# A change to a kernel

A Trainium2 kernel in raw Bass for eight cores. Each change is traced through the code before it is run; then its result is given, and at the end why.

## The inputs

From the reference program:

~~~python
kernel_name = 'mk_adaln_attn_ffn_d1_seqx_r8_202c52'
~~~

The reference program's inputs, by name, type and shape, before any split over the cores:

~~~text
x: float32 [32, 32, 256]
cond_2048: float32 [32, 256]
L0_cond_W_emb: float32 [256, 512]
L0_cond_b_emb: float32 [512]
L0_cond_g_norm: float32 [256]
L0_cond_W_qkv: float32 [256, 768]
L0_cond_g_q: float32 [16]
L0_cond_g_k: float32 [16]
L0_cond_W_out: float32 [256, 256]
L0_attn_w_qkv: float32 [768, 256]
L0_attn_b_qkv: float32 [768]
L0_attn_w_out: float32 [256, 256]
L0_attn_b_out: float32 [256]
L0_cond2_ada_w: float32 [256, 1536]
L0_cond2_ada_b: float32 [1536]
L0_cond2_qkv_w: float32 [256, 6144]
L0_cond2_qkv_b: float32 [6144]
L0_cond2_out_w: float32 [2048, 256]
L0_cond2_out_b: float32 [256]
L0_cond2_ffn_w1: float32 [256, 1024]
L0_cond2_ffn_b1: float32 [1024]
L0_cond2_ffn_w2: float32 [1024, 256]
L0_cond2_ffn_b2: float32 [256]
L0_ffn_w_gate_up: float32 [1408, 256]
L0_ffn_w_down: float32 [256, 704]
L0_ffn_norm_weight: float32 [256]
~~~

## The kernel

This version passes the check below. Parts that the changes do not touch are left out, as marked.

~~~python
from contextlib import ExitStack
import numpy as np
import concourse.bass as bass
from concourse import mybir
F32 = mybir.dt.float32
BF16 = mybir.dt.bfloat16
ALU = mybir.AluOpType
ACT = mybir.ActivationFunctionType
AX = mybir.AxisListType
CORES = 8
P = 128
NB, T, D = 32, 32, 256
B = NB // CORES
N = B * T
KD = D // P
H = 16
HD = D // H
QUAD = 32
NQ = P // QUAD
DH = 128
HG = 4
NG = H // HG
FF = 1024
KF = FF // P
F = 704
FH = F // 2
KB = (F + P - 1) // P
ROUND = 12582912.0
NEG = -1e30
LEAST = 1e-5
WARM_SET, EPS_SET, ONES_SET, ROUND_SET = 1, 3, 4, 5
VW = HD + 1
PACK1 = {"xT": KD * N, "cond": KD * B, "b_emb": 2 * KD, "g_norm": KD, "gq": 1, "gk": 1, "even": 1, "odd": 1,
         "b_qk2": 2 * KD, "b_out": KD}
ROWS = {"ada_b": 6 * D, "out_b": D, "ffn_b2": D, "norm_w": D}
PACK3 = {"qkv_b": 3 * H, "ffn_b1": KF}
ADA = 512
NA = 6 * D // ADA
def columns(pack):
    at, first = {}, 0
    for name, n in pack.items():
        at[name] = (first, first + n)
        first += n
    return at, first
AT1, N1 = columns(PACK1)
ATR, NR = columns(ROWS)
AT3, N3 = columns(PACK3)
SHAPES = {
# ... lines 49 to 53 left out
def build(nc, a, out):
    with ExitStack() as ctx:
        def sb(name, shape, dt=F32):
            return ctx.enter_context(nc.sbuf_tensor(name, shape, dt))
        sems = {}
        def sem(name):
            if name not in sems:
                sems[name] = ctx.enter_context(nc.semaphore(name))
            return sems[name]
        pack1, pack3 = sb("pack1", [P, N1]), sb("pack3", [P, N3])
        rows, b_v2 = sb("rows", [P, NR]), sb("b_v2", [1, D])
        def part(tile, at, name, k=None):
            t = tile[:, at[name][0]:at[name][1]]
            return t if k is None else t.rearrange("p (k n) -> p k n", k=k)
        xT, cond = part(pack1, AT1, "xT", KD), part(pack1, AT1, "cond", KD)
        b_emb, g_norm, gq, gk = (part(pack1, AT1, n) for n in ("b_emb", "g_norm", "gq", "gk"))
# ... lines 70 to 98 left out
        on, oT, o2T = sb("on", [P, D]), sb("oT", [P, KD, N]), sb("o2T", [P, KD, N])
# ... lines 100 to 124 left out
        qkv2_room = w_qkv2[:, :, :, :].rearrange("p c k n -> p (c k n)")
        rg, hid = qkv2_room[:, 0:F], qkv2_room[:, F:2 * F + 1]
        quant_used = KD * 2 * F + KB * D
        hq = quant_room[:, quant_used:quant_used + KB * P]
        hqT = quant_room[:, quant_used + KB * P:quant_used + 2 * KB * P].rearrange("p (k n) -> p k n", k=KB)
        ps = ctx.enter_context(nc.psum_tensor("ps", [P, 8, 512], F32))
        def bank(n, *shape, cols=512):
            t = ps[:, n, 0:cols]
            if len(shape) == 2:
                t = t.rearrange("p (a b) -> p a b", a=shape[0])
            if len(shape) == 3:
                t = t.rearrange("p (a b c) -> p a b c", a=shape[0], b=shape[1])
            return t
# ... lines 138 to 146 left out
        FOLD_BANKS = (2, 3)
# ... lines 148 to 153 left out
        def aT_by(g, h):
            return ps[:, 0 if g == NG - 1 and h >= HG // 2 else 7, h * N:(h + 1) * N]
        HF_BANKS = (0, 1, 2, 3, 6, 7)
        hf_ps, y4_ps = [bank(HF_BANKS[m % 6], cols=N) for m in range(KF)], [bank(4, cols=P), bank(5, cols=P)]
        xqT_ps = bank(5, cols=KD * N // 2).bitcast(BF16)
        gu_ps = [bank(c, cols=FH) for c in range(4)]
        HB = KB // 2
        hqT_ps = [bank(b, cols=HB * N // 2).bitcast(BF16).rearrange("p (k n) -> p k n", k=HB) for b in (6, 4)]
        down_ps = [bank(7, cols=P), bank(5, cols=P)]
        COLS = [slice(c * P, (c + 1) * P) for c in range(D // P)]
        def by_seq(t):
            return t.rearrange("p k (b t) -> p k b t", t=T)
        def heads(t, d=HD):
            return t.rearrange("p (h d) -> p h d", d=d)
# ... lines 168 to 196 left out
        def loaded(engine, name):
            engine.wait_ge(sem(name), 16)
        block = ctx.enter_context(nc.Block())
        @block.sync
        def _(sp):
            for name, dst, src in loads:
                sp.dma_start(dst, src).then_inc(sem(name), 16)
            sp.wait_ge(sem("result"), 1)
            sp.dma_start(out[:, COLS[0]], res[:, COLS[0]]).then_inc(sem("stored"), 16)
            sp.wait_ge(sem("stored"), 2 * 16)
        @block.gpsimd
        def _(pool):
            G = nc.gpsimd
# ... lines 210 to 256 left out
            for k in range(KD):
                G.tensor_scalar(xT[:, k, :], xT[:, k, :], b_out[:, k:k + 1], None, ALU.add).then_inc(sem("x_biased"), 1)
            loaded(pool, "in_rows")
            pool.wait_ge(sem("shift1_raw"), 1)
            G.tensor_tensor(shift1, shift1, ada_b[:, 0:D], ALU.add).then_inc(sem("mod_kept_shift1"), 1)
            G.tensor_scalar(nw[:, :], norm_w, 1.0, None, ALU.mult).then_inc(sem("nw_kept"), 1)
            pool.wait_ge(sem("mod_kept1"), 1)
            G.tensor_tensor(xg[:, :], gate1, out_b, ALU.mult).then_inc(sem("gate1_b"), 1)
# ... lines 265 to 275 left out
        def _(pe):
            mm, tr = nc.tensor.matmul, nc.tensor.transpose
            def accumulate(dst, pairs):
                for k, (w, m) in enumerate(pairs):
                    last = mm(dst, w, m, start=(k == 0), stop=(k == len(pairs) - 1))
                return last
            def keep_warm(n, b):
                for _ in range(n):
                    mm(ps[:, b, :], warm[:, :], warm[:, :].unsqueeze(1).broadcast_to([P, 4, P]), start=True, stop=True)
# ... lines 285 to 290 left out
            pe.wait_ge(sem("cond_spread"), 1)
            for c, name in enumerate(("in_w_scale", "in_w_shift")):
                loaded(pe, name)
                for m in range(KD):
# ... lines 295 to 315 left out
            def sum_queries():
                pe.wait_ge(sem("q_squared"), 1)
                for m in range(KD):
                    last = mm(qsum_ps[:, :, m, :], qsq[:, m, :], blk[:, 0:P:HD].rearrange("p (g r) -> p g r", r=2), start=True, stop=True)
                last.then_inc(sem("qsum_made"), 1)
            def ada(c, first, end):
                loaded(pe, f"in_ada{c}")
                for q in range(first, end, 2 if (end - first) % 2 == 0 else 1):
                    n = 2 * P if (end - first) % 2 == 0 else P
                    cols = slice(q * P, q * P + n)
                    dst = gate2_ps if c == 2 and q >= 2 else ada_ps[c][:, cols]
                    last = accumulate(dst, [(cond_rep[:, k, :], ada_w[:, c, k, cols]) for k in range(KD)])
                return last
            def fold(rr):
                accumulate(bank(FOLD_BANKS[rr], cols=D), [(w1_fold[:, k, rr * P:(rr + 1) * P], w_qkv2[:, K1, k, :]) for k in range(KD)]
                           ).then_inc(sem("fold_made"), 1)
            def scores(l):
                for half in range(2):
                    for b in range(B):
                        for k in range(KD):
                            for g in range(half * NQ // 2, (half + 1) * NQ // 2):
                                pair, seq = slice(g * QUAD, (g + 1) * QUAD), slice(b * T, (b + 1) * T)
                                last = mm(sc_ps[seq, g, k * 2 * T:(k + 1) * 2 * T], qT[pair, k, seq],
                                          kT2[pair, k, b, :, :].rearrange("p r t -> p (r t)"),
                                          start=(l == 1), stop=(l == 1 or k == KD - 1))
                    last.then_inc(sem(f"scores{l}"), 1)
                    if l == 1 and half == 0:
                        sum_queries()
            def head_out(l):
                pe.wait_ge(sem(f"vblk_made{l}"), B)
                pe.wait_ge(sem("vblk_set"), 2 * B)
                for n, t in enumerate((0, 2, 1, 3)):
                    if n % 2 == 0:
                        pe.wait_ge(sem(f"pT_made{l}"), n // 2 + 1)
                    for r in range(NQ):
                        h = NQ * t + r
                        k, g, e = h // 8, (h % 8) // 2, h % 2
                        last = mm(o_by[r * QUAD:(r + 1) * QUAD, t // 2 * B:(t // 2 + 1) * B, t % 2, :], pT[:, g * 4 + k * 2 + e, :],
                              vblk[l - 1][:, h, :, :], start=True, stop=True)
                last.then_inc(sem(f"o_made{l}"), 1)
# ... lines 356 to 404 left out
            def feature_major(n):
                for k in range(KD):
                    pe.wait_ge(sem(f"xmod_made{n}"), k + 1)
                    tr(xmT_ps[n][k], xmod[:, k * P:(k + 1) * P], ident[:, :]).then_inc(sem(f"xmT_made{n}"), 1)
            def project(g, c, dst, made):
                for h in range(HG):
                    last = accumulate(dst[:, h * N:(h + 1) * N],
                                      [(w_qkv[g][:, k, c, h * DH:(h + 1) * DH], xmT[:, k, :]) for k in range(KD)])
                last.then_inc(sem(made), 1)
# ... lines 414 to 430 left out
            def project_v(g):
                if g:
                    pe.wait_ge(sem("vh_kept"), g)
                else:
                    pe.wait_ge(sem("x1_kept"), 1)
                if g == 2:
                    pe.wait_ge(sem("wmean_made"), 1)
                accumulate(vh_ps, [(xmT[:, k, :], w_qkv[g][:, k, 2, :]) for k in range(KD)]).then_inc(sem("vh_made"), 1)
            def head_scores(g):
                pe.wait_ge(sem("kh_kept"), g + 1)
                pe.wait_ge(sem("qh_kept"), g + 1)
                if g:
                    pe.wait_ge(sem("hshifted"), g)
                for h in range(HG):
                    for b in range(B):
                        seq = slice(b * T, (b + 1) * T)
                        last = mm(hsc_ps[seq, h * T:(h + 1) * T], qh[g % 2][:, h, seq], kh[g % 2][:, h, seq],
                                  start=True, stop=True)
                last.then_inc(sem("hscores"), 1)
            def attend(g):
                pe.wait_ge(sem("vh_kept"), g + 1)
                pe.wait_ge(sem("hpT_made"), g + 1)
                if g:
                    pe.wait_ge(sem("aT_kept"), g)
                for h in range(HG):
                    last = mm(aT_by(g, h), vh[g % 2][:, h * DH:(h + 1) * DH], hpT[:, h, :], start=True, stop=True)
                    if g == NG - 1 and h == HG // 2 - 1:
                        last.then_inc(sem("aT_made"), 1)
                last.then_inc(sem("aT_made"), 1)
            def project_out(g):
                loaded(pe, f"in_w_out{2 * g // NG}")
                pe.wait_ge(sem("aT_kept"), g + 1)
                if g < NG - 1:
                    for h in range(HG):
                        n = g * HG + h
                        last = mm(y3_ps, aT[g % 2][:, h, :], w_out[:, n, :], start=(n == 0), stop=(n == H - HG - 1))
                    if g == NG - 2:
                        last.then_inc(sem("y3_made"), 1)
                    return
                for c in range(2):
                    for h in range(HG):
                        if c == 0 and h == HG // 2:
                            pe.wait_ge(sem("aT_kept"), g + 2)
                        last = mm(y3_last[c], aT[g % 2][:, h, :], w_out[:, g * HG + h, COLS[c]], start=(h == 0), stop=(h == HG - 1))
                    last.then_inc(sem("y3_last_made"), 1)
            ada(1, 2, 4).then_inc(sem("mod_made1"), 1)
            ada(2, 0, 1)
            def sizes_spread(j):
                pe.wait_ge(sem("wsum_made"), (2, 3)[j])
                if j == 0:
                    pe.wait_ge(sem("vh_kept"), 2)
                else:
                    pe.wait_ge(sem("qh_kept"), NG)
                cols = (slice(0, 2), slice(2, 3))[j]
                mm(wsum_ps[j], ones[:, :], wsum[:, cols], start=True, stop=True).then_inc(sem("wsum_spread"), 1)
            feature_major(1)
            ada(2, 1, 2).then_inc(sem("mod_made_scale2"), 1)
            project_qk(0)
            project_v(0)
            head_scores(0)
            for g in range(1, NG):
                if g == 2:
                    sizes_spread(0)
                project_qk(g)
                attend(g - 1)
                if g < NG - 1:
                    project_v(g)
                    head_scores(g)
                else:
                    head_scores(g)
                    project_v(g)
                project_out(g - 1)
            attend(NG - 1)
            project_out(NG - 1)
            ada(2, 2, 4).then_inc(sem("mod_made_gate2"), 1)
            sizes_spread(1)
            keep_warm(6, 7)
            feature_major(2)
            loaded(pe, "in_w_ff1")
            def forward(m, k):
                return mm(hf_ps[m], w_ff1[:, k, m * P:(m + 1) * P], xmT[:, k, :], start=(k == 0), stop=(k == KD - 1))
            pe.wait_ge(sem("xmT_kept2_0"), 1)
            forward(0, 0)
            forward(1, 0)
            pe.wait_ge(sem("xmT_kept2_1"), 1)
            for m in range(KF):
                if HF_BANKS[m % 6] == 3:
                    pe.wait_ge(sem("wmean_made"), 2)
                if HF_BANKS[m % 6] == 6:
                    pe.wait_ge(sem("mod_kept_gate2"), 1)
                if m >= len(HF_BANKS):
                    pe.wait_ge(sem("hT_kept"), m - len(HF_BANKS) + 1)
                if m >= 2:
                    forward(m, 0)
                forward(m, 1).then_inc(sem("hf_made"), 1)
            loaded(pe, "in_w_ff2")
            for c in range(2):
                for m in range(KF):
                    pe.wait_ge(sem("hT_kept"), m + 1)
                    last = mm(y4_ps[c], hT[:, m, :], w_ff2[:, m, COLS[c]], start=(m == 0), stop=(m == KF - 1))
                last.then_inc(sem("y4_made"), 1)
            keep_warm(9, 7)
            pe.wait_ge(sem("xq_made"), 1)
            for k in range(KD):
                last = tr(xqT_ps[:, k * N:(k + 1) * N], xq[:, k * P:(k + 1) * P], identb[:, :])
            last.then_inc(sem("xqT_made"), 1)
            pe.wait_ge(sem("wq_made"), 3)
            pe.wait_ge(sem("xqT_kept"), 1)
            for c in (0, 2, 1, 3):
                accumulate(gu_ps[c], [(xqT[:, k, :], wguq[:, k, c * FH:(c + 1) * FH]) for k in range(KD)]
                           ).then_inc(sem("gu_made"), 1)
            keep_warm(12, 7)
            pe.wait_ge(sem("zeros_set"), 2)
            for j in range(2):
                pe.wait_ge(sem("hq_made"), j + 1)
                for k in range(HB):
                    last = tr(hqT_ps[j][:, k, :], hq[:, (j * HB + k) * P:(j * HB + k + 1) * P], identb[:, :])
                last.then_inc(sem("hqT_made"), 1)
            for j in range(2):
                pe.wait_ge(sem("hqT_kept"), j + 1)
                for c in range(2):
                    for k in range(j * HB, (j + 1) * HB):
                        last = mm(down_ps[c], hqT[:, k, :], wdnq[:, k, COLS[c]], start=(k == 0), stop=(k == KB - 1))
                    if j == 1:
                        last.then_inc(sem("down_made"), 1)
        @block.scalar
        def _(act):
            f = nc.scalar.activation
            nc.scalar.preload_act_table_set("natural_log_exp_and_others")
            logs = []
            def inverse_root(dst, src, n, eps, made):
                logs.append(made)
                f(dst, src, ACT.Ln, bias=eps[:, :], scale=1.0 / n).then_inc(sem("logs_made"), 1)
                act.wait_ge(sem("logs_made"), len(logs))
                f(dst, dst, ACT.Exp, scale=-0.5).then_inc(sem(made), 1)
            act.wait_ge(sem("consts_set"), EPS_SET)
            loaded(act, "in_pack1")
            f(xsq[:, :, :], xT, ACT.Square).then_inc(sem("xsq_made"), 1)
            def fill_values(l, first, end):
                act.wait_ge(sem(f"v_made{l}"), 1)
                act.wait_ge(sem("vblk_zeroed"), 2)
                for b in range(first, end):
                    seq = slice(b * T, (b + 1) * T)
                    f(vblk[l - 1][seq, :, b, 0:HD], heads(v_ps[l - 1][seq, :]), ACT.Copy).then_inc(sem(f"vblk_made{l}"), 1)
            act.wait_ge(sem("ss_made"), 1)
            inverse_root(rstd0[:, :], ss_ps, D, eps6, "rstd0_made")
            for m in range(KD):
                act.wait_ge(sem("kT_made1"), m + 1)
                f(ksq[:, m, :], kT_ps[:, m, :], ACT.Square).then_inc(sem("k_squared"), 1)
            act.wait_ge(sem("ksum_made"), 2)
            inverse_root(kr[:, :, :], ksum_ps, HD, eps6, "kr_made")
            act.wait_ge(sem("qT_made1"), 1)
            f(qT[:, :, :], qT_ps, ACT.Copy).then_inc(sem("qT_kept1"), 1)
            act.wait_ge(sem("qT_kept1"), 1)
            f(qsq[:, :, :], qT[:, :, :], ACT.Square).then_inc(sem("q_squared"), 1)
            fill_values(1, 0, 2)
            act.wait_ge(sem("qsum_made"), 1)
            inverse_root(qr[:, :], qsum_ps.rearrange("p g k r -> p (g k r)"), HD, eps6, "qr_made")
            fill_values(1, 2, B)
            def exponentials(l, j, scale):
                if l == 1:
                    act.wait_ge(sem(f"scaled1_{j}"), 1)
                else:
                    act.wait_ge(sem("shifted2"), j + 1)
                half = slice(j * H // 2, (j + 1) * H // 2)
                f(pr[:, half, :], sc[:, half, :], ACT.Exp, scale=scale).then_inc(sem(f"exp{l}"), 1)
            def keep_fold(rr):
                act.wait_ge(sem("fold_made"), rr + 1)
                f(w_fold[:, rr, :], bank(FOLD_BANKS[rr], cols=D), ACT.Copy).then_inc(sem("fold_kept"), 1)
            for j in range(2):
                exponentials(1, j, 1.0)
            for rr in range(KD):
                keep_fold(rr)
            act.wait_ge(sem("shift1_made"), 1)
            f(shift1, ada_ps[0][:, 0:D], ACT.Copy).then_inc(sem("shift1_raw"), 1)
            act.wait_ge(sem("o2T_made"), 1)
            f(o2T[:, :, :], o2T_ps, ACT.Copy).then_inc(sem("o2T_kept"), 1)
            for k in range(KD):
                act.wait_ge(sem("q2T_made"), k + 1)
                last = f(qT[:, k, :], q2T_ps[k], ACT.Identity, bias=b_qk2[:, k:k + 1])
            last.then_inc(sem("qT_kept2"), 1)
            for j in range(2):
                exponentials(2, j, HD ** -0.5)
                fill_values(2, j, 2 * j + 1)
            def weight_size(j, w):
                f(sizes_room[j], w, ACT.Abs, accum_out=wsum[:, j:j + 1]).then_inc(sem("wsum_made"), 1)
            act.wait_ge(sem("mv1"), 1)
            inverse_root(rstd[:, 0:1], mv[:, 1:2], 1, eps6, "rstd1_made")
            act.wait_ge(sem("xm_made1"), 1)
            act.wait_ge(sem("xmT_made1"), 1)
            f(xmT[:, 0, :], xmT_ps[1][0], ACT.Copy).then_inc(sem("xmT_kept1_0"), 1)
            f(x1[:, :].rearrange("p (c n) -> p c n", c=2), y2_all, ACT.Copy).then_inc(sem("x1_kept"), 1)
            def keep_k(g):
                loaded(act, "in_pack3")
                if g >= 2:
                    act.wait_ge(sem("hscores"), g - 1)
                act.wait_ge(sem("kh_made"), g + 1)
                for h in range(HG):
                    n = H + g * HG + h
                    last = f(kh[g % 2][:, h, :], kh_ps[g % 2][:, h * N:(h + 1) * N], ACT.Identity, bias=qkv_b[:, n:n + 1])
                last.then_inc(sem("kh_kept"), 1)
            def keep_v(g):
                act.wait_ge(sem("vh_made"), g + 1)
                if g >= 2:
                    act.wait_ge(sem("aT_made"), g - 1)
                f(vh[g % 2][:, :], vh_ps, ACT.Copy).then_inc(sem("vh_kept"), 1)
            def head_exp(g):
                act.wait_ge(sem("hshifted"), g + 1)
                if g:
                    act.wait_ge(sem("hpT_made"), g)
                f(hpr[:, :, :], hsc[:, :, :], ACT.Exp, scale=DH ** -0.5).then_inc(sem("hexp"), 1)
            for g in range(NG):
                keep_k(g)
                if g == 1:
                    loaded(act, "in_wgu")
                    for k in range(KD):
                        weight_size(k, wgu[:, k, :])
                if g == 2:
                    loaded(act, "in_wdn")
                    weight_size(KD, wdn[:, :, :])
                if g < NG - 1:
                    keep_v(g)
                    head_exp(g)
                else:
                    head_exp(g)
                    keep_v(g)
            act.wait_ge(sem("mv2"), 1)
            inverse_root(rstd[:, 1:2], mv[:, 1:2], 1, eps6, "rstd2_made")
            nc.scalar.preload_act_table_set("gelu_and_others")
            for m in range(KF):
                act.wait_ge(sem("hf_made"), m + 1)
                f(hT[:, m, :], hf_ps[m], ACT.Gelu, bias=ffn_b1[:, m:m + 1]).then_inc(sem("hT_kept"), 1)
            nc.scalar.preload_act_table_set("sqrt_and_others")
            act.wait_ge(sem("xc_made"), 1)
            f(squares[:, COLS[0]], xc[:, COLS[0]], ACT.Square, accum_out=q8[:, 8:9]).then_inc(sem("ss3_made"), 1)
            act.wait_ge(sem("xc_made"), 2)
            f(squares[:, COLS[1]], xc[:, COLS[1]], ACT.Square, accum_out=q8[:, 0:1]).then_inc(sem("ss3_made"), 1)
            act.wait_ge(sem("ss3_made"), 2)
            act.wait_ge(sem("ss3_eps"), 1)
            f(q8[:, 0:1], q8[:, 0:1], ACT.Sqrt, bias=q8[:, 9:10], scale=LEAST ** 2 / D).then_inc(sem("std3_made"), 1)
            for j in range(2):
                act.wait_ge(sem("gu_made"), 2 * j + 1)
                f(rg[:, j * FH:(j + 1) * FH], gu_ps[j], ACT.Relu).then_inc(sem("relu_made"), 1)
            act.wait_ge(sem("relu_made"), 2)
            f(rg[:, FH:F], rg[:, FH:F], ACT.Square).then_inc(sem("relu_squared"), 1)
            act.wait_ge(sem("consts_set"), ROUND_SET)
            act.wait_ge(sem("hinv_made"), 1)
            f(hid[:, HB * P:F], hid[:, HB * P:F], ACT.Identity, bias=round_to[:, :], scale=q8[:, 3:4]).then_inc(sem("h_scaled1"), 1)
            act.wait_ge(sem("result"), 2)
            act.dma_start(out[:, COLS[1]], res[:, COLS[1]]).then_inc(sem("stored"), 16)
        @block.vector
        def _(dve):
            V = nc.vector
            at = {}
            def mark(name, step):
                at[name] = at["steps"] = at.get("steps", 0) + 1
            loaded(dve, "in_pack1")
            mark("gqk_made", V.tensor_tensor(kscale[:, 2:3], gq, gk, ALU.mult).then_inc(sem("vector_steps"), 1))
            V.tensor_scalar(bk2[:, 0, :], b_qk2[:, KD:2 * KD], even, None, ALU.mult)
            mark("bk2_made", V.tensor_scalar(bk2[:, 1, :], b_qk2[:, KD:2 * KD], odd, None, ALU.mult).then_inc(sem("vector_steps"), 1))
            dve.wait_ge(sem("vector_steps"), at["gqk_made"])
            V.tensor_scalar(kscale[:, 0:1], kscale[:, 2:3], even, HD ** -0.5, ALU.mult, ALU.mult)
            V.tensor_scalar(kscale[:, 1:2], kscale[:, 2:3], odd, HD ** -0.5, ALU.mult, ALU.mult).then_inc(sem("kscale_made"), 1)
            mark("b_scale_made", V.tensor_scalar(b_scale[:, :], b_emb[:, 0:KD], 1.0, None, ALU.add).then_inc(sem("vector_steps"), 1))
            dve.wait_ge(sem("rstd0_made"), 1)
            for k in range(KD):
                mark(f"xn_rms{k}", V.scalar_tensor_tensor(xn[:, k, :], xT[:, k, :], g_norm[:, k:k + 1], rstd0[:, :], ALU.mult, ALU.mult
                                                          ).then_inc(sem("vector_steps"), 1))
            dve.wait_ge(sem("mod1_made"), 1)
            for k in range(KD):
                dve.wait_ge(sem("vector_steps"), at[f"xn_rms{k}"])
                mark(f"xn_scaled{k}", V.scalar_tensor_tensor(xn[:, k, :], mod_ps[0][:, k, :], b_scale[:, k:k + 1], xn[:, k, :], ALU.add, ALU.mult
                                                             ).then_inc(sem("vector_steps"), 1))
            dve.wait_ge(sem("mod1_made"), 2)
            for k in range(KD):
                dve.wait_ge(sem("vector_steps"), at[f"xn_scaled{k}"])
                V.scalar_tensor_tensor(xn[:, k, :], mod_ps[1][:, k, :], b_emb[:, KD + k:KD + k + 1], xn[:, k, :], ALU.add, ALU.add
                                       ).then_inc(sem("xn_made"), 1)
            dve.wait_ge(sem("kscale_made"), 1)
            dve.wait_ge(sem("kr_made"), 1)
            for e in range(2):
                V.scalar_tensor_tensor(kT2[:, :, :, e, :], kT_ps.rearrange("p k (b t) -> p k b t", t=T), kscale[:, e:e + 1],
                                       by_seq(kr[:, :, :]), ALU.mult, ALU.mult).then_inc(sem("kT_kept1"), 1)
            def softmax(l):
                s = sc_ps.rearrange("p g (h t) -> p g h t", t=T)
                HALF = NQ // 2
                if l == 2:
                    dve.wait_ge(sem("exp1"), 2)
                for j in range(2):
                    hs = slice(j * H // 2, (j + 1) * H // 2)
                    dve.wait_ge(sem(f"scores{l}"), j + 1)
                    mark(f"max{l}", V.tensor_reduce(hmax[:, hs], s[:, j * HALF:(j + 1) * HALF], AX.X, ALU.max).then_inc(sem("vector_steps"), 1))
                    dve.wait_ge(sem("vector_steps"), at[f"max{l}"])
                    V.tensor_tensor(sc[:, hs, :].rearrange("p (g h) t -> p g h t", g=HALF), s[:, j * HALF:(j + 1) * HALF],
                                    hmax[:, hs].rearrange("p (g h) -> p g h", g=HALF).unsqueeze(3).broadcast_to([P, HALF, H // NQ, T]),
                                    ALU.subtract).then_inc(sem(f"shifted{l}"), 1)
                    if l == 1 and j == 1:
                        dve.wait_ge(sem("shifted1"), 2)
                        dve.wait_ge(sem("qr_made"), 1)
                        V.tensor_tensor(sc[:, hs, :], sc[:, hs, :], qr[:, hs].unsqueeze(2).broadcast_to([P, H // 2, T]), ALU.mult
                                        ).then_inc(sem("scaled1_1"), 1)
                for j in range(2):
                    hs = slice(j * H // 2, (j + 1) * H // 2)
                    dve.wait_ge(sem(f"exp{l}"), j + 1)
                    V.transpose(pT[:, hs, :].rearrange("p h t -> p (h t)"), pr[:, hs, :].rearrange("p h t -> p (h t)")
                                ).then_inc(sem(f"pT_made{l}"), 1)
                    if l == 2 and j == 0:
                        dve.wait_ge(sem("v_made2"), 1)
                        seq = slice((B - 1) * T, B * T)
                        V.tensor_copy(vblk[1][seq, :, B - 1, 0:HD], heads(v_ps[1][seq, :])).then_inc(sem("vblk_made2"), 1)
            def normalise(l):
                dve.wait_ge(sem(f"o_made{l}"), 1)
                mark(f"rinv_made{l}", V.reciprocal(rinv[:, :].rearrange("p (m s) -> p m s", s=2), o_by[:, :, :, HD]).then_inc(sem("vector_steps"), 1))
                dve.wait_ge(sem("vector_steps"), at[f"rinv_made{l}"])
                V.tensor_tensor(on[:, :].rearrange("p (m s d) -> p m s d", s=2, d=HD), o_by[:, :, :, 0:HD],
                                rinv[:, :].rearrange("p (m s) -> p m s", s=2).unsqueeze(3).broadcast_to([P, KD * B, 2, HD]), ALU.mult
                                ).then_inc(sem("on_made"), 1)
                dve.wait_ge(sem("on_made"), l)
                V.transpose(oT[:, :, :].rearrange("p k n -> p (k n)"), on[:, :]).then_inc(sem(f"oT_kept{l}"), 1)
            def keep_mod(cols, src, name):
                loaded(dve, "in_rows")
                dve.wait_ge(sem(f"mod_made{name}"), 1)
                V.tensor_tensor(mod[:, cols], src, ada_b[:, cols], ALU.add).then_inc(sem(f"mod_kept{name}"), 1)
            def keep_scale(scale, cols, src, made, name):
                loaded(dve, "in_rows")
                dve.wait_ge(sem(made), 1)
                mark(name, V.scalar_tensor_tensor(scale, src, 1.0, ada_b[:, cols], ALU.add, ALU.add).then_inc(sem("vector_steps"), 1))
            softmax(1)
            normalise(1)
            dve.wait_ge(sem("vector_steps"), at["bk2_made"])
# ... lines 761 to 769 left out
            def layer_norm(n, src, scale, shift):
                dve.wait_ge(sem("vector_steps"), at[f"stats{n}"])
                V.bn_aggr(mv[:, :], stats[:, :]).then_inc(sem(f"mv{n}"), 1)
                dve.wait_ge(sem(f"mv{n}"), 1)
                V.scalar_tensor_tensor(xm[:, :].rearrange("p (c n) -> p c n", c=2), src, mv[:, 0:1], scale.rearrange("p (c n) -> p c n", c=2),
                                       ALU.subtract, ALU.mult).then_inc(sem(f"xm_made{n}"), 1)
                dve.wait_ge(sem(f"xm_made{n}"), 1)
                dve.wait_ge(sem(f"rstd{n}_made"), 1)
                for cols in COLS:
                    V.scalar_tensor_tensor(xmod[:, cols], xm[:, cols], rstd[:, n - 1:n], shift[:, cols], ALU.mult, ALU.add
                                           ).then_inc(sem(f"xmod_made{n}"), 1)
            def keep_xmT(n, k):
                dve.wait_ge(sem(f"xmT_made{n}"), k + 1)
                V.tensor_copy(xmT[:, k, :], xmT_ps[n][k]).then_inc(sem(f"xmT_kept{n}_{k}"), 1)
# ... lines 784 to 786 left out
            dve.wait_ge(sem("vector_steps"), at["scale1_made"])
# ... lines 788 to 792 left out
            def keep_q(g):
                loaded(dve, "in_pack3")
                dve.wait_ge(sem("qh_made"), g + 1)
                if g >= 2:
                    dve.wait_ge(sem("hscores"), g - 1)
                V.tensor_tensor(qh[g % 2][:, :, :], qh_ps[g % 2].rearrange("p (h n) -> p h n", n=N),
                                qkv_b[:, g * HG:(g + 1) * HG].unsqueeze(2).broadcast_to([P, HG, N]), ALU.add
                                ).then_inc(sem("qh_kept"), 1)
            def soft_heads(g):
                s = hsc_ps.rearrange("p (h t) -> p h t", t=T)
                def by_head(t):
                    return t[:, :].unsqueeze(2).broadcast_to([P, HG, T])
                dve.wait_ge(sem("hscores"), g + 1)
                mark("hmax", V.tensor_reduce(hm[:, :], s, AX.X, ALU.max).then_inc(sem("vector_steps"), 1))
                dve.wait_ge(sem("vector_steps"), at["hmax"])
                if g:
# ... lines 809 to 812 left out
                dve.wait_ge(sem("vector_steps"), at["hsum"])
                mark("hinv", V.reciprocal(hi[:, :], hi[:, :]).then_inc(sem("vector_steps"), 1))
                dve.wait_ge(sem("vector_steps"), at["hinv"])
                mark("hprob", V.tensor_tensor(hpr[:, :, :], hpr[:, :, :], by_head(hi), ALU.mult).then_inc(sem("vector_steps"), 1))
                dve.wait_ge(sem("vector_steps"), at["hprob"])
# ... lines 818 to 825 left out
            def keep_a(g):
                parts = 2 if g == NG - 1 else 1
                n = HG // parts
                for j in range(parts):
                    dve.wait_ge(sem("aT_made"), g + 1 + j)
                    hs, first = slice(j * n, (j + 1) * n), 2 * H + g * HG + j * n
                    V.tensor_tensor(aT[g % 2][:, hs, :], ps[:, 0 if j else 7, j * n * N:(j + 1) * n * N].rearrange("p (h n) -> p h n", n=N),
                                    qkv_b[:, first:first + n].unsqueeze(2).broadcast_to([P, n, N]), ALU.add
                                    ).then_inc(sem("aT_kept"), 1)
            def unit(j):
                dve.wait_ge(sem("wsum_spread"), j + 1)
                if j == 0:
                    mark("wgu_sum0", V.tensor_copy(wstat[:, 2:3], wsum_ps[0][:, 0:1]).then_inc(sem("vector_steps"), 1))
                    dve.wait_ge(sem("vector_steps"), at["wgu_sum0"])
                    mark("wgu_sum", V.tensor_tensor(wstat[:, 0:1], wsum_ps[0][:, 1:2], wstat[:, 2:3], ALU.add).then_inc(sem("vector_steps"), 1))
                    dve.wait_ge(sem("vector_steps"), at["wgu_sum"])
                    V.tensor_scalar(wstat[:, 0:1], wstat[:, 0:1], 1.0 / (2 * F * D), 1e-5, ALU.mult, ALU.max).then_inc(sem("wmean_made"), 1)
                else:
                    V.tensor_scalar(wstat[:, 1:2], wsum_ps[1], 1.0 / (F * D), 1e-5, ALU.mult, ALU.max).then_inc(sem("wmean_made"), 1)
                dve.wait_ge(sem("wmean_made"), j + 1)
                mark("wscale_made", V.reciprocal(wstat[:, 2 + j:3 + j], wstat[:, j:j + 1]).then_inc(sem("vector_steps"), 1))
                mark("wstep_made", V.tensor_scalar(wstat[:, 4 + j:5 + j], wstat[:, j:j + 1], (LEAST, 1.0)[j] / 127.0, None, ALU.mult).then_inc(sem("vector_steps"), 1))
                dve.wait_ge(sem("vector_steps"), at["wscale_made"])
            PIECES = [(wgu[:, 0, :], wguq[:, 0, :], 0), (wgu[:, 1, :], wguq[:, 1, :], 0), (wdn[:, :, :], wdnq, 1)]
            def quantise(piece, step):
                w, wq, j = PIECES[piece]
                if step == 0:
                    mark(f"w_rounded{piece}", V.tensor_scalar(w, w, wstat[:, 2 + j:3 + j], ROUND, ALU.mult, ALU.add
                                                              ).then_inc(sem("vector_steps"), 1))
                if step == 1:
                    dve.wait_ge(sem("vector_steps"), at[f"w_rounded{piece}"])
                    mark(f"w_capped{piece}", V.tensor_scalar(wq, w, ROUND, 1.0, ALU.subtract, ALU.min
                                                             ).then_inc(sem("vector_steps"), 1))
                if step == 2:
                    dve.wait_ge(sem("vector_steps"), at[f"w_capped{piece}"])
                    V.tensor_scalar(wq, wq, -1.0, None, ALU.max).then_inc(sem("wq_made"), 1)
            keep_q(0)
            soft_heads(0)
            for g in range(1, NG):
                if g == 2:
                    unit(0)
                    quantise(0, 0)
                if g == 3:
                    for step in range(3):
                        quantise(1, step)
                keep_q(g)
                keep_a(g - 1)
                if g == 2:
                    quantise(0, 1)
                    quantise(0, 2)
                soft_heads(g)
            dve.wait_ge(sem("y3_made"), 1)
            dve.wait_ge(sem("mod_kept1"), 1)
            dve.wait_ge(sem("vector_steps"), at["scale2_made"])
            mark("y3_gated", V.tensor_tensor(y_gated[:, :], y3_ps, gate1, ALU.mult).then_inc(sem("vector_steps"), 1))
            keep_a(NG - 1)
            dve.wait_ge(sem("vector_steps"), at["y3_gated"])
            dve.wait_ge(sem("xg_biased"), 1)
            mark("xg_most", V.tensor_tensor(xg[:, :], xg[:, :], y_gated[:, :], ALU.add).then_inc(sem("vector_steps"), 1))
            def gated(y_ps, made, gate, dst, name):
                for c in range(2):
                    dve.wait_ge(sem(made), c + 1)
                    mark(f"{name}_gated{c}", V.tensor_tensor(y_gated[:, COLS[c]], y_ps[c], gate[:, COLS[c]], ALU.mult).then_inc(sem("vector_steps"), 1))
                    dve.wait_ge(sem("vector_steps"), at[f"{name}_gated{c}"])
                    V.tensor_tensor(dst[:, COLS[c]], dst[:, COLS[c]], y_gated[:, COLS[c]], ALU.add).then_inc(sem(f"{name}_made"), 1)
                    yield c
            dve.wait_ge(sem("vector_steps"), at["xg_most"])
            for c in gated(y3_last, "y3_last_made", gate1, xg, "xg"):
                dve.wait_ge(sem("xg_made"), c + 1)
                mark("stats2", V.bn_stats(stats[:, 6 * c:6 * c + 6], xg[:, COLS[c]]).then_inc(sem("vector_steps"), 1))
            layer_norm(2, xg[:, :].rearrange("p (c n) -> p c n", c=2), scale2, shift2)
            for k in range(KD):
                keep_xmT(2, k)
            keep_mod(slice(2 * ADA + D, 3 * ADA), gate2_ps, "_gate2")
            unit(1)
            for step in range(3):
                quantise(2, step)
            dve.wait_ge(sem("mod_kept_gate2"), 1)
            S_STD, S_ZMAX, S_MAX, S_INV, S_RSTD, S_STEP, S_CUBE, S_LEAST, S_HALF, S_EPS = range(10)
            col = [q8[:, j:j + 1] for j in range(10)]
            dve.wait_ge(sem("xc_biased"), 1)
            dve.wait_ge(sem("nw_kept"), 1)
            for c in gated(y4_ps, "y4_made", gate2, xc, "xc"):
                dve.wait_ge(sem("xc_made"), c + 1)
                mark("z_made", V.tensor_tensor(z[:, COLS[c]], xc[:, COLS[c]], nw[:, COLS[c]], ALU.mult).then_inc(sem("vector_steps"), 1))
                dve.wait_ge(sem("vector_steps"), at["z_made"])
                mark("zmax_made", V.tensor_reduce(hmax2[:, c:c + 1], z[:, COLS[c]], AX.X, ALU.max, apply_absolute_value=True).then_inc(sem("vector_steps"), 1))
                if c == 0:
                    dve.wait_ge(sem("ss3_made"), 1)
                    V.tensor_scalar(col[S_EPS], col[S_HALF], LEAST ** 2 / D, 1e-5 * LEAST ** 2, ALU.mult, ALU.add).then_inc(sem("ss3_eps"), 1)
            dve.wait_ge(sem("vector_steps"), at["zmax_made"])
            dve.wait_ge(sem("std3_made"), 1)
            mark("xmax_made", V.tensor_scalar(col[S_MAX], hmax2[:, 0:1], hmax2[:, 1:2], col[S_STD], ALU.max, ALU.max).then_inc(sem("vector_steps"), 1))
            dve.wait_ge(sem("vector_steps"), at["xmax_made"])
            mark("xinv_made", V.reciprocal(col[S_INV], col[S_MAX]).then_inc(sem("vector_steps"), 1))
            dve.wait_ge(sem("vector_steps"), at["xinv_made"])
            mark("x_scaled", V.tensor_scalar(z[:, :], z[:, :], col[S_INV], 127.0, ALU.mult, ALU.mult).then_inc(sem("vector_steps"), 1))
            dve.wait_ge(sem("vector_steps"), at["x_scaled"])
            V.tensor_scalar(xq[:, :], z[:, :], ROUND, ROUND, ALU.add, ALU.subtract).then_inc(sem("xq_made"), 1)
            mark("rstd_made", V.reciprocal(col[S_RSTD], col[S_STD]).then_inc(sem("vector_steps"), 1))
            dve.wait_ge(sem("vector_steps"), at["rstd_made"])
            dve.wait_ge(sem("vector_steps"), at["wstep_made"])
            mark("xstep_made", V.tensor_scalar(col[S_STEP], col[S_MAX], col[S_RSTD], wstat[:, 4:5], ALU.mult, ALU.mult).then_inc(sem("vector_steps"), 1))
            dve.wait_ge(sem("xqT_made"), 1)
            V.tensor_scalar(xqT[:, :, :].rearrange("p k n -> p (k n)"), xqT_ps, -128.0, 127.0, ALU.max, ALU.min).then_inc(sem("xqT_kept"), 1)
            dve.wait_ge(sem("vector_steps"), at["xstep_made"])
            mark("xstep3_made", V.tensor_scalar(col[S_CUBE], col[S_STEP], col[S_STEP], col[S_STEP], ALU.mult, ALU.mult).then_inc(sem("vector_steps"), 1))
            dve.wait_ge(sem("vector_steps"), at["xstep3_made"])
            mark("cube_inv", V.reciprocal(col[S_LEAST], col[S_CUBE]).then_inc(sem("vector_steps"), 1))
            dve.wait_ge(sem("vector_steps"), at["cube_inv"])
            mark("least_made", V.tensor_scalar(hid[:, F:F + 1], col[S_LEAST], 1e-5, None, ALU.mult).then_inc(sem("vector_steps"), 1))
            first, second = slice(0, FH), slice(FH, F)
            dve.wait_ge(sem("gu_made"), 2)
            dve.wait_ge(sem("relu_made"), 1)
            mark("up_gated", V.tensor_tensor(hid[:, first], gu_ps[2], rg[:, first], ALU.mult).then_inc(sem("vector_steps"), 1))
            dve.wait_ge(sem("vector_steps"), at["up_gated"])
            mark("hid_made0", V.tensor_tensor(hid[:, first], hid[:, first], rg[:, first], ALU.mult).then_inc(sem("vector_steps"), 1))
            dve.wait_ge(sem("gu_made"), 4)
            dve.wait_ge(sem("relu_squared"), 1)
            mark("hid_made1", V.tensor_tensor(hid[:, second], gu_ps[3], rg[:, second], ALU.mult).then_inc(sem("vector_steps"), 1))
            dve.wait_ge(sem("vector_steps"), at["hid_made0"])
            dve.wait_ge(sem("vector_steps"), at["hid_made1"])
            dve.wait_ge(sem("vector_steps"), at["least_made"])
            mark("hmax_made", V.tensor_reduce(hmax2[:, 0:1], hid[:, 0:F + 1], AX.X, ALU.max, apply_absolute_value=True).then_inc(sem("vector_steps"), 1))
            dve.wait_ge(sem("vector_steps"), at["hmax_made"])
            mark("hpart_made", V.tensor_scalar(col[S_MAX], hmax2[:, 0:1], 1.0 / 127.0, None, ALU.mult).then_inc(sem("vector_steps"), 1))
            dve.wait_ge(sem("vector_steps"), at["hpart_made"])
            V.reciprocal(col[S_INV], col[S_MAX]).then_inc(sem("hinv_made"), 1)
            dve.wait_ge(sem("hinv_made"), 1)
            HALVES = ((0, HB * P, 0, HB), (HB * P, F, HB, KB))
            for j, (first, end, _, _) in enumerate(HALVES):
                if j == 0:
                    mark("h_scaled0", V.tensor_scalar(hid[:, first:end], hid[:, first:end], col[S_INV], ROUND, ALU.mult, ALU.add
                                                      ).then_inc(sem("vector_steps"), 1))
                    dve.wait_ge(sem("vector_steps"), at["h_scaled0"])
                else:
                    dve.wait_ge(sem("h_scaled1"), 1)
                V.tensor_scalar(hq[:, first:end], hid[:, first:end], ROUND, None, ALU.subtract).then_inc(sem("hq_made"), 1)
            for j, (_, _, first, end) in enumerate(HALVES):
                dve.wait_ge(sem("hqT_made"), j + 1)
                V.tensor_scalar(hqT[:, first:end, :], hqT_ps[j], -128.0, 127.0, ALU.max, ALU.min).then_inc(sem("hqT_kept"), 1)
            mark("hstep_made", V.tensor_scalar(col[S_STEP], col[S_MAX], col[S_CUBE], wstat[:, 1:2], ALU.mult, ALU.mult).then_inc(sem("vector_steps"), 1))
            dve.wait_ge(sem("vector_steps"), at["hstep_made"])
            for c in range(2):
                dve.wait_ge(sem("down_made"), c + 1)
                V.scalar_tensor_tensor(res[:, COLS[c]], down_ps[c], col[S_STEP], x1[:, COLS[c]], ALU.mult, ALU.add).then_inc(sem("result"), 1)
def layout(inputs):
    i = {n: np.asarray(v) for n, v in inputs.items()}
    def rows_first(w):
        return w.reshape(-1, P, w.shape[-1]).transpose(1, 0, 2)
    def column(v):
        return v.reshape(-1, P).T
    def small_heads(w):
        return w.reshape(KD, 2, NQ, HD, -1).transpose(2, 1, 3, 0, 4).reshape(P, KD, -1)
    order = small_heads(np.arange(D)[:, None])[:, :, 0].T.reshape(-1)
    w1 = i["L0_cond_W_out"][order][:, order]
    w_qkv1 = i["L0_cond_W_qkv"].reshape(KD, P, 3, D).transpose(1, 0, 2, 3)
    parity = (np.arange(P) // HD % 2).astype(np.float32)
    w2 = i["L0_attn_w_qkv"].T
    w_qkv2 = small_heads(w2).reshape(P, KD, 3, D)
    b2 = i["L0_attn_b_qkv"]
    w_down = np.concatenate([i["L0_ffn_w_down"].T, np.zeros((KB * P - F, D), np.float32)])
    shared = {
        "rows": np.tile(np.concatenate([i["L0_cond2_ada_b"], i["L0_cond2_out_b"], i["L0_cond2_ffn_b2"],
                                        i["L0_ffn_norm_weight"]]), (P, 1)),
        "b_v2": b2[None, 2 * D:],
        "w_emb": i["L0_cond_W_emb"].reshape(KD, P, 2, D).transpose(2, 1, 0, 3),
        "w_k1": w_qkv1[:, :, 1], "w_qv1": w_qkv1[:, :, 0::2].transpose(2, 0, 1, 3),
        "w1_fold": rows_first(w1.T), "w1_apply": rows_first(w1), "w_k2": w_qkv2[:, :, 1], "w_qv2": w_qkv2[:, :, 0::2].transpose(0, 2, 1, 3),
        "w_out2": small_heads(i["L0_attn_w_out"].T), "ada_w": i["L0_cond2_ada_w"].reshape(KD, P, NA, ADA).transpose(2, 1, 0, 3),
        "w_gate_up": rows_first(i["L0_ffn_w_gate_up"].T), "w_down": rows_first(w_down),
        "w_qkv": i["L0_cond2_qkv_w"].reshape(KD, P, 3, NG, HG * DH).transpose(3, 1, 0, 2, 4),
        "w_out": i["L0_cond2_out_w"].reshape(2, H // 2, P, D).transpose(0, 2, 1, 3), "w_ff1": rows_first(i["L0_cond2_ffn_w1"]),
        "w_ff2": rows_first(i["L0_cond2_ffn_w2"]),
        "pack3": np.concatenate([column(i["L0_cond2_qkv_b"]), column(i["L0_cond2_ffn_b1"])], 1),
    }
    maps = []
    for c in range(CORES):
        x = i["x"][c * B:(c + 1) * B].reshape(N, D)
        cond = i["cond_2048"][c * B:(c + 1) * B]
        own = {
            "pack1": np.concatenate([
                rows_first(x.T).reshape(P, -1), rows_first(cond.T).reshape(P, -1), column(i["L0_cond_b_emb"]),
                column(i["L0_cond_g_norm"]), np.tile(i["L0_cond_g_q"], P // HD)[:, None],
                np.tile(i["L0_cond_g_k"], P // HD)[:, None], (1 - parity)[:, None], parity[:, None],
                column(b2[:2 * D]), column(i["L0_attn_b_out"])], 1),
        }
        maps.append({n: np.ascontiguousarray(v) for n, v in {**shared, **own}.items()})
        shared = {n: maps[0][n] for n in shared}
    return maps
def kernel(**inputs):
    import concourse.bacc as bacc
    from concourse.bass_utils import run_bass_kernel_spmd
    nc = bacc.Bacc("TRN2", target_bir_lowering=False, num_devices=1)
    aps = {n: nc.dram_tensor(f"in_{n}", s, F32, kind="ExternalInput").ap() for n, s in SHAPES.items()}
    out = nc.dram_tensor("out", (N, D), F32, kind="ExternalOutput").ap()
    build(nc, aps, out)
    maps = [{f"in_{n}": v for n, v in m.items()} for m in layout(inputs)]
    r = run_bass_kernel_spmd(nc, maps, core_ids=list(range(CORES)))
    return np.concatenate([r.results[c]["out"].reshape(B, T, D) for c in range(CORES)])
~~~

## The check

Each version is built for the chip and then run in the instruction-level simulator with its race detector on. The run must end, and the outputs must be finite and agree with the reference within bounds. A version can fail by a data race, a semaphore race, a deadlock, NaN or inf, wrong values, a read of memory that it has not written, or a refusal by the build. The simulator fills memory that was never written with NaN and refuses most reads of bytes that still belong to an earlier tile.

## Change 1, to the kernel above

~~~diff
--- before.py
+++ after.py
@@ -536,7 +536,7 @@
             last.then_inc(sem("xqT_made"), 1)
             pe.wait_ge(sem("wq_made"), 3)
             pe.wait_ge(sem("xqT_kept"), 1)
-            for c in (0, 2, 1, 3):
+            for c in range(4):
                 accumulate(gu_ps[c], [(xqT[:, k, :], wguq[:, k, c * FH:(c + 1) * FH]) for k in range(KD)]
                            ).then_inc(sem("gu_made"), 1)
             keep_warm(12, 7)
@@ -668,9 +668,10 @@
             act.wait_ge(sem("ss3_made"), 2)
             act.wait_ge(sem("ss3_eps"), 1)
             f(q8[:, 0:1], q8[:, 0:1], ACT.Sqrt, bias=q8[:, 9:10], scale=LEAST ** 2 / D).then_inc(sem("std3_made"), 1)
-            for j in range(2):
-                act.wait_ge(sem("gu_made"), 2 * j + 1)
-                f(rg[:, j * FH:(j + 1) * FH], gu_ps[j], ACT.Relu).then_inc(sem("relu_made"), 1)
+            act.wait_ge(sem("gu_made"), 1)
+            f(rg[:, 0:FH], gu_ps[0], ACT.Relu).then_inc(sem("relu_made"), 1)
+            act.wait_ge(sem("relu_made"), 1)
+            f(rg[:, 0:FH], rg[:, 0:FH], ACT.Square).then_inc(sem("relu_squared"), 1)
             act.wait_ge(sem("relu_made"), 2)
             f(rg[:, FH:F], rg[:, FH:F], ACT.Square).then_inc(sem("relu_squared"), 1)
             act.wait_ge(sem("consts_set"), ROUND_SET)
@@ -936,13 +937,11 @@
             mark("least_made", V.tensor_scalar(hid[:, F:F + 1], col[S_LEAST], 1e-5, None, ALU.mult).then_inc(sem("vector_steps"), 1))
             first, second = slice(0, FH), slice(FH, F)
             dve.wait_ge(sem("gu_made"), 2)
-            dve.wait_ge(sem("relu_made"), 1)
-            mark("up_gated", V.tensor_tensor(hid[:, first], gu_ps[2], rg[:, first], ALU.mult).then_inc(sem("vector_steps"), 1))
-            dve.wait_ge(sem("vector_steps"), at["up_gated"])
-            mark("hid_made0", V.tensor_tensor(hid[:, first], hid[:, first], rg[:, first], ALU.mult).then_inc(sem("vector_steps"), 1))
-            dve.wait_ge(sem("gu_made"), 4)
-            dve.wait_ge(sem("relu_squared"), 1)
-            mark("hid_made1", V.tensor_tensor(hid[:, second], gu_ps[3], rg[:, second], ALU.mult).then_inc(sem("vector_steps"), 1))
+            V.tensor_scalar(rg[:, second], gu_ps[1], 0.0, None, ALU.max).then_inc(sem("relu_made"), 1)
+            for j, half in enumerate((first, second)):
+                dve.wait_ge(sem("gu_made"), 3 + j)
+                dve.wait_ge(sem("relu_squared"), 1 + j)
+                mark(f"hid_made{j}", V.tensor_tensor(hid[:, half], gu_ps[2 + j], rg[:, half], ALU.mult).then_inc(sem("vector_steps"), 1))
             dve.wait_ge(sem("vector_steps"), at["hid_made0"])
             dve.wait_ge(sem("vector_steps"), at["hid_made1"])
             dve.wait_ge(sem("vector_steps"), at["least_made"])
~~~

### Trace

1. The diff, hunk by hunk.
 - PE: the `gu_ps` loop goes from order 0, 2, 1, 3 to 0, 1, 2, 3. It touches PSUM banks 0 to 3 and semaphore `gu_made`.
 - ACT: the two `Relu` calls become one `Relu` on `rg[:, 0:FH]`, a wait `relu_made >= 1`, and a `Square` in place on that half that increments `relu_squared`. The old wait for 2 and the `Square` of `rg[:, FH:F]` stay.
 - DVE: a new `tensor_scalar` max with 0.0 from `gu_ps[1]` into `rg[:, second]` increments `relu_made`. Two multiplications, one per half, replace three; they wait `gu_made` 3 and 4 and `relu_squared` 1 and 2.

2. PE order and banks. `gu_ps = [bank(c, cols=FH) for c in range(4)]`, with FH = 352, so each result is 1408 bytes in its own 2 KiB bank. After trip c = 0 `gu_made` is 1 (bank 0, first gate half), then 2 (bank 1, second gate half), 3 (bank 2, first up half) and 4 (bank 3, second up half). ACT waits for 1 and reads bank 0. DVE waits for 2 and reads bank 1, then waits for 3 and reads bank 2, then for 4 and reads bank 3. Each count names the bank that is read, since one engine makes the increments and the Trainium skill's page on TensorE says that matmuls complete in program order.

3. Could a bank be shared by two engines at once? ACT on bank 0, DVE on bank 1 and PE on bank 2 are three different banks. DVE reads banks 2 and 3 only after their matmuls have incremented. `keep_warm(12, 7)` writes bank 7, away from all four. There is no collision here.

4. Legality of the new DVE instruction. `V.tensor_scalar(rg[:, second], gu_ps[1], 0.0, None, ALU.max)` has one PSUM input and an F32 SBUF output, 352 elements on each side. The new products take one input from PSUM and one from SBUF, so the limit of one PSUM tensor input is kept. The ACT `Square` is in place on F32 SBUF, as the old one on the second half was.

5. Who used the bytes of `rg[:, second]` before DVE writes them? `rg` is `qkv2_room[:, 0:F]`, over `w_qkv2`, which PE reads in `fold` and in left-out projections. DVE writes after `gu_made >= 2`, which PE increments after its printed fold matmuls in program order. The neighbouring `hid` is likewise written by DVE without more. The load's own landing lies before PE's use of the weights; the exact lines for that wait are left out, and the same room's use is unchanged.

6. `relu_squared`. Its two increments both come from ACT, first half and then second half. DVE waits for 1 before reading the first half and for 2 before the second. The second `Square` is behind `act.wait_ge(sem("relu_made"), 2)`, which needs both relus. If the increments of `relu_made` are sound, this chain is too.

7. `relu_made`, the semaphore that now has two sources. Its increments are:
 - ACT: `f(rg[:, 0:FH], gu_ps[0], ACT.Relu).then_inc(sem("relu_made"), 1)`
 - DVE: `V.tensor_scalar(rg[:, second], gu_ps[1], 0.0, None, ALU.max).then_inc(sem("relu_made"), 1)`

 Its waits are ACT's `act.wait_ge(sem("relu_made"), 1)` and ACT's wait for 2. Is the first wait met only by ACT's own `Relu`? The answer turns on whether DVE's increment is ordered after it.

8. What orders the DVE relu? In front of it stand `least_made`'s chain (`xstep_made`, `xstep3_made`, `cube_inv`), all on DVE, and `gu_made >= 2`, from PE. PE's second group waits for `wq_made` 3 and `xqT_kept` 1, both met before the loop begins. Nothing in PE's trip c = 1 waits on ACT. The last ACT event that DVE has waited for is `std3_made`, which precedes the `Relu` in ACT's program. The removed `dve.wait_ge(sem("relu_made"), 1)` was the only DVE wait on ACT's relu, and the diff moves nothing equivalent in front of the new instruction. So no edge leads from ACT's `Relu` to DVE's increment.

9. A schedule by hand. `gu_made` goes to 1 and ACT starts the `Relu`, 352 elements. `gu_made` goes to 2 and DVE starts its max. If DVE finishes first, `relu_made` becomes 1 through DVE. ACT's `wait_ge(relu_made, 1)` passes with its own `Relu` unfinished, and the `Square` reads and overwrites `rg[:, 0:FH]`, which that `Relu` may still be writing. On the other order ACT's increment comes first and the wait means what it says. Either increment can therefore meet the wait.

10. Is it harmless because both instructions run on ACT? The Trainium skill's page on the Vector engine reports that a ScalarE accumulator output used as the next operation's `scale` was read stale without a semaphore, so queue order is no ordering of the data. The kernel itself guards such pairs with a wait. The consequence on data would be an unordered write and read of `rg[:, 0:FH]`, but its root is the ambiguous count.

11. Compare another semaphore with two sources: `vblk_made2` is incremented by ACT and by DVE, but PE waits for the full total B = 4, so no subset can meet it. The wait for 2 on `relu_made` is of that kind. The wait for 1 is not.

12. Remaining places. Deadlock: PE, DVE and ACT reach their counts, since `relu_made` totals 2, `relu_squared` totals 2 and `gu_made` totals 4. Arithmetic: relu squared times up is formed on each half, equal to the old product. `hid_made0` and `hid_made1` are both marked before `hmax_made` waits for them. ACT's later `h_scaled1` on `hid` waits for `hinv_made`, after all of DVE's products.

13. Weighing. Values, banks, counts and operands hold up. The one fault is `act.wait_ge(sem("relu_made"), 1)`, which an unordered DVE increment can satisfy in place of ACT's own. The ambiguity is in the program on every schedule, while stale data shows only on some. The forecast is that the race detector refuses it as a semaphore race; a report of the data race on `rg[:, 0:FH]` is the second possibility.

Verdict before the run: it fails with a semaphore race (chance of passing: 6 in 100).

### Result

The version failed with a semaphore race.

~~~text
SemaphoreRace: Activation (I-896) waits for semaphore $246 relu_made >= 1, which can be met by Activation (I-894) (incremented it to 1) and also by DVE (I-1202) (incremented it to 2): on hardware the wait may pass after either.
~~~

## Trying a fix

Steps 7 to 9 found this fault. In the message, I-896 is Activation's wait `relu_made >= 1` on $246, I-894 its Relu and I-1202 DVE's unordered max. Activation's wait needs a count that only Activation raises; existing `relu_squared` can supply it without another semaphore.

~~~diff
--- before.py
+++ after.py
@@ -670,8 +670,8 @@
             f(q8[:, 0:1], q8[:, 0:1], ACT.Sqrt, bias=q8[:, 9:10], scale=LEAST ** 2 / D).then_inc(sem("std3_made"), 1)
             act.wait_ge(sem("gu_made"), 1)
-            f(rg[:, 0:FH], gu_ps[0], ACT.Relu).then_inc(sem("relu_made"), 1)
+            f(rg[:, 0:FH], gu_ps[0], ACT.Relu).then_inc(sem("relu_squared"), 1)
+            act.wait_ge(sem("relu_squared"), 1)
+            f(rg[:, 0:FH], rg[:, 0:FH], ACT.Square).then_inc(sem("relu_squared"), 1)
             act.wait_ge(sem("relu_made"), 1)
-            f(rg[:, 0:FH], rg[:, 0:FH], ACT.Square).then_inc(sem("relu_squared"), 1)
-            act.wait_ge(sem("relu_made"), 2)
             f(rg[:, FH:F], rg[:, FH:F], ACT.Square).then_inc(sem("relu_squared"), 1)
             act.wait_ge(sem("consts_set"), ROUND_SET)
@@ -941,5 +941,5 @@
             for j, half in enumerate((first, second)):
                 dve.wait_ge(sem("gu_made"), 3 + j)
-                dve.wait_ge(sem("relu_squared"), 1 + j)
+                dve.wait_ge(sem("relu_squared"), 2 + j)
                 mark(f"hid_made{j}", V.tensor_tensor(hid[:, half], gu_ps[2 + j], rg[:, half], ALU.mult).then_inc(sem("vector_steps"), 1))
             dve.wait_ge(sem("vector_steps"), at["hid_made0"])
~~~

`relu_made` is now raised only by DVE and ends at 1; `relu_squared` is raised only by Activation and ends at 3. Activation's waits for 1 on each name exactly one producer, and DVE's waits for 2 and 3 name the two Squares. No semaphore is added. The remaining risk is a hidden fault on the reused room of `rg[:, second]`, whose earlier uses are partly left out; it looks small. Chance of passing: 92 in 100.

The patched version passed the check.

The pass confirms that the patch cures the fault: `relu_squared` now counts only Activation's `Relu` and two `Square` calls, and `relu_made` only DVE's max. The patched version was not run on a chip. Nothing of the change or its overlap is given up. "needs a count that only Activation raises" is too strict: a DVE increment ordered after the wait, or after the `Relu`'s increment, would also be safe.

## Why change 1 failed

The rule comes from the message: a wait must not be one that unordered increments can meet in each other's place. Before the change ACT made both increments of `relu_made`, and DVE only waited on it.

The results on a chip could be wrong. If DVE's count came first, the `Square` of `rg[:, 0:FH]` could start before the `Relu` was complete, and the Trainium skill's PSUM page says that engine-attached updates fire on completion, so it is the `Relu`'s own count that shows its data finished. Stale elements on a chip: not run.

The trace in hindsight. The forecast was right. Steps 7 and 8 decided it and hold. The result settles step 13's choice: the report is on the semaphore, not on the bytes of `rg[:, 0:FH]`. The message puts DVE's increment second in the run, so the detector judged possible orders. Step 5 rested on left-out lines for the loading of `w_qkv2`; the patched version writes the same bytes there and passed the same check. The trace named no separate second fault, and the run showed none.

To carry over. When work moves to another engine and keeps its semaphore, list every increment of that semaphore and check each wait below the full total: if an unordered increment from the other engine can supply the count, the wait no longer proves its own producer finished.
